# Ternary feed-forward layers around a tanh recurrence and guided trajectory mixing

A Trainium2 kernel in raw Bass, and a series of changes to it. Each change is traced through the code, then its result is given.

The kernel keeps 32 tiles of 128 rows (32 time steps of 4 sequences) in X and handles them in rounds r, each cut into 32 recurrence steps k. In a step the tensor engine adds the recurrent products to a PSUM bank Z, the scalar engine takes the tanh into h_hi and HF, and the vector engine stores the remainder h_lo, ordered by z_ready, h_ready and hlo_ready. Between the steps, the fill functions of the engines carry four tiles at different stages: pre (feed-forward and input product), first (second feed-forward), traj (trajectory and guides) and last (window sum and final norm). The pool engine computes the square roots and some elementwise products. Nearly every value has its own semaphore, raised once per tile and awaited with the tile's count n_pre, n_a, n_b or n_c.

## The inputs

The reference program's inputs, by name, type and shape:

~~~text
L0_attn_x: float32 [4, 1024, 128]
L0_attn_Wi: float32 [128, 128]
L0_attn_bi: float32 [128]
L0_attn_Wh: float32 [128, 128]
L0_attn_bh: float32 [128]
L0_ffn_w_up: float32 [512, 128]
L0_ffn_w_down: float32 [128, 512]
L1_attn_guidance_trajectories: float32 [64, 128]
L1_ffn_attn_mask: bool [512, 512]
L1_ffn_Wg: float32 [128, 16]
L1_ffn_Wq: float32 [16, 128, 64]
L1_ffn_bq: float32 [16, 64]
L1_ffn_Wkv: float32 [16, 128, 128]
L1_ffn_bkv: float32 [16, 128]
L1_ffn_Wo: float32 [16, 64, 128]
L1_ffn_bo: float32 [128]
L1_ffn_ln_g: float32 [128]
L1_ffn_ln_b: float32 [128]
~~~

## The kernel

This version passes the check below. Parts that the changes do not touch are left out, as marked.

~~~python
import math
from contextlib import ExitStack
import concourse.bass as bass
from concourse import mybir
fp32 = mybir.dt.float32
fp16 = mybir.dt.float16
bf16 = mybir.dt.bfloat16
ALU = mybir.AluOpType
ACT = mybir.ActivationFunctionType
P = 128
BATCH = 4
TIME = 1024
D = 128
FF = 512
BLOCKS = FF // P
STEPS = P // BATCH
TILES = TIME * BATCH // P
GUIDES = 64
WINDOW = 8
LN_EPS = 1e-5
RMS_EPS = 1e-8
MAG_EPS = 1e-6
WSUM_EPS = 1e-8
GUIDE = 0.4
LO = 2048.0
FIRST_LOOP, END_LOOP = 4, 30
def build(nc, x, wup_t, wdown_t, wi_t, wh_t, b_i, b_h, guides, ln_g, ln_b, ident32, ident16, diag_mask,
          window_mats, window_eps, out):
    ctx = ExitStack()
    with ctx:
        def sb(name, shape, dt=fp32):
            return ctx.enter_context(nc.sbuf_tensor(name, shape, dt))
        def bank(name, dt=fp32):
            return ctx.enter_context(nc.psum_tensor(name, [P, 512], dt))
        def sem(name):
            return ctx.enter_context(nc.semaphore(name))
        X = sb("X", [P, TILES * D])
        up_w = sb("up_w", [P, FF], fp16)
        down_w = sb("down_w", [P, BLOCKS * D], fp16)
        wh_parts = sb("wh_parts", [P, 3, P], bf16)
        wi_parts = sb("wi_parts", [P, 3, P], bf16)
        bias_parts = sb("bias_parts", [P, P], bf16)
        ones16 = sb("ones16", [P, P], bf16)
        ones32 = sb("ones32", [P, P])
        id32 = sb("id32", [P, P])
        id16 = sb("id16", [P, P], fp16)
        dmask = sb("dmask", [P, 2 * P])
# ... lines 48 to 73 left out
        F = {}
# ... lines 75 to 110 left out
        Z = [bank("Z0"), bank("Z1")]
        HF = bank("HF")
        U = [bank("U0"), bank("U1")]
        T = bank("T")
        DN = bank("DN")
        A = bank("A")
        S = {}
# ... lines 118 to 134 left out
        def after(eng, name, n):
            if isinstance(n, int) and n <= 0:
                return
            eng.wait_ge(S[name], n)
        def tile_of(t):
            return X[:, bass.ds(t * D, D)]
        def stages(r):
            if isinstance(r, int):
                return (r + 1 < TILES, 0 <= r - 1 < TILES, 0 <= r - 2 < TILES, 0 <= r - 3 < TILES)
            return True, True, True, True
        def pre_count(r):
            return min(r + 2, TILES) if isinstance(r, int) else r + 2
        @block.sync
        def _(sp):
# ... lines 149 to 172 left out
            sp.dma_start(id16[:], ident16).then_inc(S["in_c"], 16)
            sp.dma_start(weps[:], window_eps).then_inc(S["in_c"], 16)
            sp.dma_start(wmats[:], window_mats).then_inc(S["in_c"], 16)
            for c in range(4):
# ... lines 177 to 188 left out
        def _(pool):
            nc.gpsimd.memset(p_half[:], 0.5).then_inc(S["pconst"], 1)
            nc.gpsimd.memset(p_mhalf[:], -0.5).then_inc(S["pconst"], 1)
            pool.wait_ge(S["pconst"], 2)
            def g_low(s, n, half):
                f = F[s]
                after(pool, s + f"g{half}", n)
                b = slice(2 * half, 2 * half + 2)
                nc.gpsimd.tensor_tensor(
                    f["g_parts"][:, b, 1, :], f["g"][:, half * 256:half * 256 + 256].rearrange("p (b c) -> p b c", b=2),
                    f["g_parts"][:, b, 0, :], ALU.subtract).then_inc(S[s + f"glo{half}"], 1)
            def root(dst, src, exponent, need, made, n):
                after(pool, need, n)
                nc.gpsimd.tensor_tensor(dst, src, exponent, ALU.pow).then_inc(S[made], 1)
            def fill(r, par):
                pre, first, traj, last = stages(r)
                n_pre, n_a, n_b, n_c = r + 2, r, r - 1, r - 2
                if pre:
                    root(F["pre"]["sd"][:], F["pre"]["mv"][:, 1:3], p_half[:], "preve", "presd", n_pre)
                if first:
                    root(F["post"]["sd"][:], F["post"]["mv"][:, 1:3], p_half[:], "postve", "postsd", n_a)
                if traj:
                    root(e_r[:], e_mv[:, 2:3], p_mhalf[:], "eve", "er", n_b)
                if pre:
                    g_low("pre", n_pre, 0)
                    g_low("pre", n_pre, 1)
                if traj:
                    root(mag[:], mag2[:], p_half[:, 0:1], "mag2", "mag", n_b)
                if last:
                    root(N2["r"][:], N2["mv"][:, 2:3], p_mhalf[:], "n2ve", "n2r", n_c)
                    nc.gpsimd.tensor_tensor(N2["xb"][:], x5[:], half_b[:], ALU.add).then_inc(S["n2xb"], 1)
                if traj:
                    after(pool, "c1", n_b)
                    after(pool, "unit", n_b)
                    after(pool, "v", n_b - 1)
                    nc.gpsimd.tensor_tensor(vn[:], unit[:], c1[:].to_broadcast([P, D]), ALU.mult).then_inc(S["vn"], 1)
                if last:
                    after(pool, "n2u", n_c)
                    nc.gpsimd.tensor_tensor(N2["ug"][:], N2["u"][:], half_g[:], ALU.mult).then_inc(S["n2ug"], 1)
                if isinstance(r, int) and r == 0:
                    root(gsm[:, 2:3], gsm[:, 0:1], p_half[0:GUIDES, 0:1], "gprep", "gps", 2)
                if pre:
                    root(F["pre"]["rms"][:], F["pre"]["ss"][:], p_half[:, 0:1], "press", "prerms", n_pre)
                if isinstance(r, int) and r == 0:
                    root(gscale[:], gmax2[:], p_half[:, 0:1], "gprep", "gps", 6)
                if first:
                    g_low("post", n_a, 0)
                    g_low("post", n_a, 1)
                if pre:
                    root(ln_r[:], ln_mv[:, 2:3], p_mhalf[:], "lnve", "lnr", n_pre)
                if first:
                    root(F["post"]["rms"][:], F["post"]["ss"][:], p_half[:, 0:1], "postss", "postrms", n_a)
                    root(N1["r"][:], N1["mv"][:, 2:3], p_mhalf[:], "n1ve", "n1r", n_a)
                    if isinstance(r, int):
                        after(pool, "lnready", 2)
                    nc.gpsimd.tensor_tensor(N1["xb"][:], x3[:], half_b[:], ALU.add).then_inc(S["n1xb"], 1)
                    after(pool, "n1u", n_a)
                    nc.gpsimd.tensor_tensor(N1["ug"][:], N1["u"][:], half_g[:], ALU.mult).then_inc(S["n1ug"], 1)
            fill(-1, 1)
            for r in range(FIRST_LOOP):
                fill(r, r % 2)
            with pool.Fori(FIRST_LOOP, END_LOOP, 2) as r:
                fill(r, 0)
                fill(r + 1, 1)
# ... lines 253 to 255 left out
        def _(act):
            def step(r, par, k):
                cols = slice(BATCH * k, BATCH * k + BATCH)
                act.wait_ge(z_ready, r * STEPS + (k + 1))
                nc.scalar.activation(h_hi[par][:, cols], Z[par][:, cols], ACT.Tanh)
                nc.scalar.activation(HF[:, cols], Z[par][:, cols], ACT.Tanh).then_inc(h_ready, 1)
            def high(dst, src, need, made, n, scale=1.0):
                after(act, need, n)
                nc.scalar.activation(dst, src, ACT.Copy, scale=scale).then_inc(S[made], 1)
            def gelu_high(s, n, half):
                after(act, s + f"up{half}", n)
                after(act, s + "gram", n - 1)
                nc.scalar.activation(F[s]["g_parts"][:, 2 * half:2 * half + 2, 0, :],
                                     U[half][:, 0:256].rearrange("p (b c) -> p b c", b=2), ACT.Gelu)
            def gelu_full(s, n, half):
                after(act, s + f"glo{half}", n - 1)
                nc.scalar.activation(F[s]["g"][:, half * 256:half * 256 + 256], U[half][:, 0:256],
                                     ACT.Gelu).then_inc(S[s + f"g{half}"], 1)
            def fill(r, par, k):
                pre, first, traj, last = stages(r)
                n_pre, n_a, n_b, n_c = r + 2, r, r - 1, r - 2
                if k == 6 and pre:
                    high(F["pre"]["a_hi"][:], T[:, 0:P], "prexsT", "prea_hi", n_pre)
                if k == 8 and pre:
                    gelu_high("pre", n_pre, 0)
                if k == 9 and pre:
                    gelu_full("pre", n_pre, 0)
                    gelu_high("pre", n_pre, 1)
                if k == 10:
                    if pre:
                        gelu_full("pre", n_pre, 1)
                    if first:
                        high(F["post"]["a_hi"][:], T[:, 0:P], "postxsT", "posta_hi", n_a)
                if k == 11 and traj:
                    after(act, "diff", n_b)
                    nc.scalar.activation(sq_junk[:], diff[:], ACT.Square, accum_out=mag2[:]).then_inc(S["mag2"], 1)
                if k == 12 and traj:
                    after(act, "mag", n_b)
                    after(act, "v", n_b - 1)
                    nc.scalar.activation(mw[:], mag[:], ACT.Tanh, scale=2.0).then_inc(S["mw"], 1)
                if k == 15 and traj:
                    high(u_hi[:], T[:, 0:P], "unitT", "uhi", n_b)
                if k == 17 and first:
                    gelu_high("post", n_a, 0)
                if k == 18 and first:
                    gelu_full("post", n_a, 0)
                    gelu_high("post", n_a, 1)
                if k == 19:
                    if first:
                        gelu_full("post", n_a, 1)
                    if traj:
                        after(act, "dots", n_b)
                        nc.scalar.activation(th[:], A[0:GUIDES, 0:P], ACT.Tanh).then_inc(S["th"], 1)
                if k == 24 and pre:
                    high(xn_hi[:], T[:, 0:P], "xnT", "xnhi", n_pre)
                if k == 25 and traj:
                    high(ex_hi[:], ex[:], "ex", "exhi", n_b)
                if k == 31 and traj:
                    after(act, "win", n_b - 1)
                    high(v_hi[par][:], v[:], "v", "vhi", n_b, 1.0 / LO)
            def iteration(r, par, rnn=True):
                for k in range(STEPS):
                    if rnn:
                        step(r, par, k)
                    fill(r, par, k)
            act.dma_start(rw32[:, 0, :], wi_t).then_inc(S["in_r"], 16)
            act.dma_start(rw32[:, 1, :], wh_t).then_inc(S["in_r"], 16)
            act.wait_ge(S["memset"], 1)
            for i in range(3):
                act.dma_start(rbias[32 * i:32 * i + 1, 0, :], b_i).then_inc(S["in_b"], 16)
                act.dma_start(rbias[32 * i:32 * i + 1, 1, :], b_h).then_inc(S["in_b"], 16)
            act.dma_start(g32[:], guides).then_inc(S["in_g"], 16)
            act.dma_start(half_g[:], ln_g.partition_broadcast(P)).then_inc(S["in_ln"], 16)
            act.dma_start(half_b[:], ln_b.partition_broadcast(P)).then_inc(S["in_ln"], 16)
            act.wait_ge(S["in_w"], 32)
            for i in range(2):
                nc.scalar.activation(wtmp[:, i, :], w32[:, i, :], ACT.Abs,
                                     accum_out=absum[:, i:i + 1]).then_inc(S["abs"], 1)
            iteration(-1, 1, rnn=False)
            for r in range(FIRST_LOOP):
# ... lines 336 to 344 left out
        def _(dve):
            def step(r, par, k):
                cols = slice(BATCH * k, BATCH * k + BATCH)
                dve.wait_ge(h_ready, r * STEPS + (k + 1))
                nc.vector.tensor_tensor(h_lo[par][:, cols], HF[:, cols], h_hi[par][:, cols],
                                        ALU.subtract).then_inc(hlo_ready, 1)
            def stats(dst, src, made):
                nc.vector.bn_stats(dst, src).then_inc(S[made], 1)
            def aggr(dst, src, need, made, n):
                after(dve, need, n)
                dve.sem_inc(S["passed"], 1)
                nc.vector.bn_aggr(dst, src).then_inc(S[made], 1)
            def add_eps(mv, need, made, n):
                after(dve, need, n)
                nc.vector.tensor_scalar(mv[:, 2:3], mv[:, 1:2], LN_EPS, None, ALU.add).then_inc(S[made], 1)
            def double_norm_eps(mv, need, made, n):
                after(dve, need, n)
                nc.vector.tensor_scalar(mv[:, 2:3], mv[:, 1:2], 1.0 + LN_EPS, LN_EPS * LN_EPS,
                                        ALU.mult, ALU.add).then_inc(S[made], 1)
            def normalise(dst, src, mv, scale, need, made, n):
                after(dve, need, n)
                nc.vector.tensor_scalar(dst, src, mv[:, 0:1], scale, ALU.subtract, ALU.mult).then_inc(S[made], 1)
            def low(dst, src, hi, need, made, n):
                after(dve, need, n)
                nc.vector.tensor_tensor(dst, src, hi, ALU.subtract).then_inc(S[made], 1)
            def ffn_den(s, n):
                f = F[s]
                after(dve, s + "sd", n)
                nc.vector.scalar_tensor_tensor(f["den"][:], f["sd"][:, 1:2], RMS_EPS, f["sd"][:, 0:1],
                                               ALU.mult, ALU.add).then_inc(S[s + "den"], 1)
            def ffn_scale(s, n):
                f = F[s]
                after(dve, s + "den", n)
                nc.vector.reciprocal(f["scale"][:], f["den"][:]).then_inc(S[s + "scale"], 1)
            def sum_squares(s, n):
                f = F[s]
                after(dve, s + "gram", n)
                nc.vector.scalar_tensor_tensor(f["junk"][:], DN[:, P:3 * P], 1.0, dmask[:], ALU.mult, ALU.mult,
                                               accum_out=f["ss"][:]).then_inc(S[s + "ss"], 1)
            def out_den(s, n):
                f = F[s]
                after(dve, s + "rms", n)
                nc.vector.tensor_scalar(f["rden"][:], f["rms"][:], 2.0 / math.sqrt(FF), 2.0 * RMS_EPS,
                                        ALU.mult, ALU.add).then_inc(S[s + "rden"], 1)
            def out_scale(s, n):
                f = F[s]
                after(dve, s + "rden", n)
                nc.vector.reciprocal(f["rs"][:], f["rden"][:]).then_inc(S[s + "rs"], 1)
            def ffn_out(s, n, dst, res):
                f = F[s]
                after(dve, s + "rs", n)
                nc.vector.scalar_tensor_tensor(dst, DN[:, 0:P], f["rs"][:], res, ALU.mult,
                                               ALU.add).then_inc(S[s + "y"], 1)
            def fill(r, par, k):
                pre, first, traj, last = stages(r)
# ... lines 400 to 402 left out
                if k == 0:
                    if pre:
                        stats(fp["bn"][:], tile_of(r + 1), "prebn")
                    if last:
                        after(dve, "vhi", n_c)
                        nc.vector.scalar_tensor_tensor(v_lo[pc][:], v_hi[pc][:], -LO, v[:], ALU.mult,
                                                       ALU.add).then_inc(S["vlo"], 1)
                    if pre:
                        aggr(fp["mv"][:, 0:2], fp["bn"][:], "prebn", "premv", n_pre)
                if k == 1:
                    if pre:
                        add_eps(fp["mv"], "premv", "preve", n_pre)
                    if first:
                        after(dve, "hT", n_a)
                        nc.vector.tensor_tensor(x2[pa][:], T[:, 0:P], x1[pa][:], ALU.add).then_inc(S["x2"], 1)
                        after(dve, "x2", n_a)
                        stats(fa["bn"][:], x2[pa][:], "postbn")
                if k == 2:
                    if first:
                        aggr(fa["mv"][:, 0:2], fa["bn"][:], "postbn", "postmv", n_a)
                    if traj:
                        after(dve, "n1ug", n_b)
                        after(dve, "n1xb", n_b)
                        nc.vector.tensor_tensor(x4[pb][:], N1["ug"][:], N1["xb"][:], ALU.add).then_inc(S["x4"], 1)
                    if first:
                        add_eps(fa["mv"], "postmv", "postve", n_a)
                    if traj:
                        after(dve, "x4", n_b)
                        stats(e_bn[:], x4[pb][:], "ebn")
                if k == 3:
                    if traj:
                        aggr(e_mv[:, 0:2], e_bn[:], "ebn", "emv", n_b)
                    if pre:
                        ffn_den("pre", n_pre)
                    if traj:
                        add_eps(e_mv, "emv", "eve", n_b)
                    if pre:
                        ffn_scale("pre", n_pre)
                if k == 4:
                    if pre:
                        normalise(fp["xs"][:], tile_of(r + 1), fp["mv"], fp["scale"][:], "prescale", "prexs", n_pre)
                    if first:
                        ffn_den("post", n_a)
                    if first:
                        ffn_scale("post", n_a)
                if k == 5:
                    if first:
                        normalise(fa["xs"][:], x2[pa][:], fa["mv"], fa["scale"][:], "postscale", "postxs", n_a)
                    if traj:
                        normalise(emb[pb][:], x4[pb][:], e_mv, e_r[:], "er", "emb", n_b)
                    if last:
                        after(dve, "win", n_c)
                        e_col = 1 if isinstance(r, int) and r == 3 else 0
                        nc.vector.tensor_tensor(wden[:], A[:, D:D + 1], weps[:, e_col:e_col + 1],
                                                ALU.max).then_inc(S["wden"], 1)
                if k == 6:
                    if last:
                        after(dve, "wden", n_c)
                        nc.vector.reciprocal(wrec[:], wden[:]).then_inc(S["wrec"], 1)
                        after(dve, "wrec", n_c)
                        nc.vector.tensor_tensor(wscale[:], wrec[:], gscale[:], ALU.mult).then_inc(S["wscale"], 1)
                    if pre:
                        low(fp["a_lo"][:], T[:, 0:P], fp["a_hi"][:], "prea_hi", "prea_lo", n_pre)
                if k == 7 and last:
                    after(dve, "wscale", n_c)
                    nc.vector.scalar_tensor_tensor(x5[:], A[:, 0:D], wscale[:], x4[pc][:], ALU.mult,
                                                   ALU.add).then_inc(S["x5"], 1)
                if k == 8 and last:
                    after(dve, "x5", n_c)
                    stats(N2["bn"][:], x5[:], "n2bn")
                if k == 10:
                    if traj:
                        after(dve, "shift", 32 * n_b)
                        nc.vector.tensor_tensor(diff[:], emb[pb][:], emb_before[:], ALU.subtract).then_inc(S["diff"], 1)
                    if first:
                        low(fa["a_lo"][:], T[:, 0:P], fa["a_hi"][:], "posta_hi", "posta_lo", n_a)
                if k == 11 and last:
                    aggr(N2["mv"][:, 0:2], N2["bn"][:], "n2bn", "n2mv", n_c)
                    double_norm_eps(N2["mv"], "n2mv", "n2ve", n_c)
                if k == 14 and last:
                    normalise(N2["u"][:], x5[:], N2["mv"], N2["r"][:], "n2r", "n2u", n_c)
                if k == 17 and last:
                    after(dve, "n2ug", n_c)
                    after(dve, "n2xb", n_c)
                    nc.vector.tensor_tensor(tile_of(r - 3), N2["ug"][:], N2["xb"][:], ALU.add).then_inc(S["x6"], 1)
                if k == 12 and traj:
                    after(dve, "mag", n_b)
                    nc.vector.tensor_scalar(magc[:], mag[:], MAG_EPS, None, ALU.max).then_inc(S["magc"], 1)
                    after(dve, "magc", n_b)
                    nc.vector.reciprocal(irec[:], magc[:]).then_inc(S["irec"], 1)
                    after(dve, "irec", n_b)
                    nc.vector.scalar_tensor_tensor(imag[:], mag[:], MAG_EPS, irec[:], ALU.is_gt,
                                                   ALU.mult).then_inc(S["imag"], 1)
                if k == 13 and traj:
                    after(dve, "mw", n_b)
                    nc.vector.tensor_tensor(mwg[:], mw[:], igscale[:], ALU.mult).then_inc(S["mwg"], 1)
                    after(dve, "imag", n_b)
                    after(dve, "vn", n_b - 1)
                    nc.vector.tensor_scalar(unit[:], diff[:], imag[:], None, ALU.mult).then_inc(S["unit"], 1)
                    after(dve, "mwg", n_b)
                    nc.vector.tensor_scalar(c1[:], mwg[:], (1.0 - GUIDE) * LO, None, ALU.mult).then_inc(S["c1"], 1)
                if k == 15 and traj:
                    low(u_lo[:], T[:, 0:P], u_hi[:], "uhi", "ulo", n_b)
# ... lines 506 to 514 left out
                if k == 20:
                    if pre:
                        aggr(ln_mv[:, 0:2], ln_bn[:], "lnbn", "lnmv", n_pre)
                    if traj:
                        after(dve, "th", n_b)
                        nc.vector.tensor_scalar(omt[:], th[:], -1.0, 1.0, ALU.mult, ALU.add).then_inc(S["omt"], 1)
                    if pre:
                        add_eps(ln_mv, "lnmv", "lnve", n_pre)
                if k in (21, 23) and traj:
                    half = (k - 21) // 2
                    c = slice(half * P // 2, (half + 1) * P // 2)
                    after(dve, "omt", n_b)
                    nc.vector.reciprocal(rec[:, c], omt[:, c]).then_inc(S[f"rec{half}"], 1)
                if k == 22 and pre:
                    normalise(xn[:], x1[1 - par][:], ln_mv, ln_r[:], "lnr", "xn", n_pre)
                if k == 24:
                    if traj:
                        after(dve, "rec1", n_b)
                        nc.vector.scalar_tensor_tensor(ex[:], th[:], 1.0, rec[:], ALU.add,
                                                       ALU.mult).then_inc(S["ex"], 1)
                    if pre:
                        low(xn_lo[:], T[:, 0:P], xn_hi[:], "xnhi", "xnlo", n_pre)
# ... lines 537 to 543 left out
                if k == 28:
                    if first:
                        ffn_out("post", n_a, x3[:], x2[pa][:])
                    if traj:
                        after(dve, "infl", n_b)
                        nc.vector.reciprocal(rsum[:], A[:, D:D + 1]).then_inc(S["rsum"], 1)
                    if first:
                        after(dve, "posty", n_a)
                        stats(N1["bn"][:], x3[:], "n1bn")
                if k == 29:
                    if first:
                        aggr(N1["mv"][:, 0:2], N1["bn"][:], "n1bn", "n1mv", n_a)
                    if traj:
                        after(dve, "rsum", n_b)
                        nc.vector.tensor_scalar(c2[:], rsum[:], mw[:], GUIDE * LO, ALU.mult,
                                                ALU.mult).then_inc(S["c2"], 1)
                    if first:
                        double_norm_eps(N1["mv"], "n1mv", "n1ve", n_a)
                if k == 30 and traj:
                    after(dve, "c2", n_b)
                    after(dve, "vn", n_b)
                    nc.vector.scalar_tensor_tensor(v[:, 0:D], A[:, 0:D], c2[:], vn[:], ALU.mult, ALU.add)
                    nc.vector.tensor_scalar(v[:, D:D + 1], mw[:], LO, None, ALU.mult).then_inc(S["v"], 1)
                if k == 30 and first:
                    normalise(N1["u"][:], x3[:], N1["mv"], N1["r"][:], "n1r", "n1u", n_a)
            def iteration(r, par, rnn=True):
                for k in range(STEPS):
                    if rnn:
                        step(r, par, k)
                    if isinstance(r, int) and r == -1:
                        first_tile(k)
                    if isinstance(r, int) and r == 0:
                        prepare_guides(k)
                    fill(r, par, k)
            done = [0]
            def chain(instruction):
                done[0] += 1
                instruction.then_inc(S["parts"], 1)
                dve.wait_ge(S["parts"], done[0])
            def ternary_weights():
                dve.wait_ge(S["thr_sum"], 1)
                chain(nc.vector.tensor_scalar(thr[:, 0:2], A[:, 0:2], 0.5 / (FF * D), None, ALU.mult))
                chain(nc.vector.tensor_scalar(thr[:, 2:4], A[:, 0:2], -0.5 / (FF * D), None, ALU.mult))
                dve.wait_ge(S["abs"], 2)
                for i, w in enumerate((up_w, down_w)):
                    chain(nc.vector.tensor_scalar(wtmp[:, i, :], w32[:, i, :], thr[:, 2 + i:3 + i], None, ALU.is_lt))
                    nc.vector.scalar_tensor_tensor(w[:], w32[:, i, :], thr[:, i:i + 1], wtmp[:, i, :], ALU.is_gt,
                                                   ALU.subtract).then_inc(S["tern"], 1)
            def recurrent_weights():
                dve.wait_ge(S["in_r"], 32)
                for w, i in ((wi_parts, 0), (wh_parts, 1)):
                    chain(nc.vector.tensor_copy(w[:, 0, :], rw32[:, i, :]))
                    chain(nc.vector.tensor_tensor(rtmp[:, i, :], rw32[:, i, :], w[:, 0, :], ALU.subtract))
                    chain(nc.vector.tensor_copy(w[:, 1, :], rtmp[:, i, :]))
                    chain(nc.vector.tensor_tensor(w[:, 2, :], rtmp[:, i, :], w[:, 1, :], ALU.subtract))
                dve.wait_ge(S["in_b"], 96)
                chain(nc.vector.tensor_tensor(rbias[:, 0, :], rbias[:, 0, :], rbias[:, 1, :], ALU.add))
                chain(nc.vector.tensor_copy(rbias_p[:, 0, :], rbias[:, 0, :]))
                chain(nc.vector.tensor_tensor(rbias[:, 1, :], rbias[:, 0, :], rbias_p[:, 0, :], ALU.subtract))
                chain(nc.vector.tensor_copy(rbias_p[:, 1, :], rbias[:, 1, :]))
                chain(nc.vector.tensor_tensor(rbias_p[:, 2, :], rbias[:, 1, :], rbias_p[:, 1, :], ALU.subtract))
                for i in range(3):
                    nc.vector.tensor_copy(bias_parts[32 * i:32 * i + 1, :],
                                          rbias_p[32 * i:32 * i + 1, i, :]).then_inc(S["tern"], 1)
            def first_tile(k):
                if k == 0:
                    dve.wait_ge(S["in_x0"], 16)
                if k == 5:
                    ternary_weights()
                if k == 11:
                    recurrent_weights()
                if k == 16:
                    dve.wait_ge(S["in_c"], 80)
            def prepare_guides(k):
                if k == 0:
                    dve.wait_ge(S["in_x"], 64)
                if k == 10:
                    dve.wait_ge(S["in_g"], 16)
                    nc.vector.tensor_tensor(gwork[:], g32[:], g32[:], ALU.mult).then_inc(S["gprep"], 1)
                if k == 11:
                    dve.wait_ge(S["gprep"], 1)
# ... lines 625 to 627 left out
                if k == 13:
                    dve.wait_ge(S["in_ln"], 32)
                    nc.vector.tensor_scalar(half_g[:], half_g[:], 0.5, None, ALU.mult).then_inc(S["lnready"], 1)
                    nc.vector.tensor_scalar(half_b[:], half_b[:], 0.5, None, ALU.mult).then_inc(S["lnready"], 1)
                if k == 14:
                    dve.wait_ge(S["gpe"], 1)
                    nc.vector.reduce_max(gone[0:1, 0:1], A[0:1, 0:GUIDES], mybir.AxisListType.X).then_inc(S["gprep"], 1)
                if k == 15:
                    dve.wait_ge(S["gprep"], 4)
                    nc.vector.tensor_scalar(gone[0:1, 1:2], gone[0:1, 0:1], 1.0, None, ALU.max).then_inc(S["gprep"], 1)
                if k == 18:
                    dve.wait_ge(S["gpe"], 2)
                    nc.vector.tensor_copy(gmax2[:], A[:, 64:65]).then_inc(S["gprep"], 1)
                if k == 22:
                    dve.wait_ge(S["gps"], 2)
                    nc.vector.reciprocal(igscale[:], gscale[:]).then_inc(S["gprep"], 1)
                    nc.vector.tensor_scalar(gsm[:, 3:4], gsm[:, 2:3], RMS_EPS, None, ALU.max).then_inc(S["gprep"], 1)
                if k == 25:
                    dve.wait_ge(S["gprep"], 8)
                    nc.vector.reciprocal(gsm[:, 4:5], gsm[:, 3:4]).then_inc(S["gprep"], 1)
                    nc.vector.tensor_scalar(gval[:], g32[:], igscale[0:GUIDES, :], None, ALU.mult).then_inc(S["gprep"], 1)
                if k == 26:
                    dve.wait_ge(S["gprep"], 10)
                    nc.vector.tensor_scalar(gwork[:], g32[:], gsm[:, 4:5], None, ALU.mult).then_inc(S["gprep"], 1)
                    nc.vector.tensor_copy(guide_val[:, 0, 0:D], gval[:]).then_inc(S["gprep"], 1)
                if k == 28:
# ... lines 654 to 666 left out
            nc.vector.memset(rbias[:], 0.0).then_inc(S["memset"], 1)
            nc.vector.memset(ones16[:], 1.0).then_inc(S["ones"], 1)
            nc.vector.memset(bias_parts[:], 0.0).then_inc(S["ones"], 1)
            dve.wait_ge(S["ones"], 3)
            iteration(-1, 1, rnn=False)
# ... lines 672 to 681 left out
        def _(pe):
            def mm(dst, stationary, moving, start, stop):
                return nc.tensor.matmul(dst, stationary, moving, start=start, stop=stop, skip_group_check=True)
            def high_step(r, par, k):
                cols = slice(BATCH * k, BATCH * k + BATCH)
                before = slice(cols.start - BATCH, cols.start) if k else slice(P - BATCH, P)
                src = h_hi[par if k else 1 - par]
                pe.wait_ge(h_ready, r * STEPS + k)
                for part in (2, 1, 0):
                    mm(Z[par][:, cols], wh_parts[:, part, :], src[:, before], False, False)
            def low_step(r, par, k):
                cols = slice(BATCH * k, BATCH * k + BATCH)
                before = slice(cols.start - BATCH, cols.start) if k else slice(P - BATCH, P)
                src = h_lo[par if k else 1 - par]
                pe.wait_ge(hlo_ready, r * STEPS + k)
                mm(Z[par][:, cols], wh_parts[:, 1, :], src[:, before], False, False)
                mm(Z[par][:, cols], wh_parts[:, 0, :], src[:, before], False, True).then_inc(z_ready, 1)
            def clip(n):
                return min(n, TILES) if isinstance(n, int) else n
            def free(bank_readers):
                for i, (name, n) in enumerate(bank_readers):
                    if i == 0 or isinstance(n, int):
                        after(pe, name, clip(n))
            def up(s, n, i, readers):
                b, part = i // 2, i % 2
                if i == 0:
                    after(pe, s + "a_lo", n)
                if i in (0, 4):
                    free([(name + str(i // 4), m) for name, m in readers])
                a = F[s]["a_lo" if part else "a_hi"]
                last = mm(U[b // 2][:, (b % 2) * P:(b % 2) * P + P], up_w[:, b * P:b * P + P], a[:], part == 0, part == 1)
                if i in (3, 7):
                    last.then_inc(S[s + f"up{i // 4}"], 1)
            def down(s, n, i, readers):
                b, part = i // 2, i % 2
                if i == 0:
                    free(readers)
                if i in (0, 4):
                    after(pe, s + f"glo{i // 4}", n)
                mm(DN[:, 0:P], F[s]["g_parts"][:, b, part, :], down_w[:, b * D:b * D + D], i == 0, i == 7)
            def gram(s, b):
                g = F[s]["g_parts"]
                last = mm(DN[:, P:3 * P], g[:, b, 0, :], g[:, b, :, :].rearrange("p a c -> p (a c)"), b == 0,
                          b == BLOCKS - 1)
                if b == BLOCKS - 1:
                    last.then_inc(S[s + "gram"], 1)
            def transpose(src, need, made, n, readers):
                free(readers)
                after(pe, need, n)
                nc.tensor.transpose(T[:, 0:P], src, id32[:]).then_inc(S[made], 1)
            def input_product(n, par, i):
                if i == 0:
                    after(pe, "xnlo", n)
                w, a = [(wi_parts[:, 0, :], xn_hi[:]), (wi_parts[:, 0, :], xn_lo[:]), (wi_parts[:, 1, :], xn_hi[:]),
                        (wi_parts[:, 1, :], xn_lo[:]), (wi_parts[:, 2, :], xn_hi[:]), (bias_parts[:], ones16[:])][i]
                last = mm(Z[1 - par][:, 0:P], w, a, i == 0, False)
                if isinstance(n, int) and n == 1 and i == 5:
                    last.then_inc(z_ready, 1)
            def middle(r, par, k):
                pre, first, traj, last = stages(r)
                if k in (7, 8) and pre:
                    up("pre", r + 2, 4 * (k - 7), [("postg", r - 1)])
                if k in (11, 12) and pre:
                    down("pre", r + 2, 3 + 4 * (k - 11), None)
                if k in (16, 17) and first:
                    up("post", r, 4 * (k - 16), [("preg", r + 2)])
                if k in (20, 21) and first:
                    down("post", r, 4 * (k - 20), [("prey", r + 2)])
                if k in (25, 26) and pre:
                    input_product(r + 2, par, 4 * (k - 25))
            def fill(r, par, k):
                pre, first, traj, last = stages(r)
                pa, pb, pc = 1 - par, par, 1 - par
                if k == 0 and first:
# ... lines 756 to 758 left out
                    mm(T[:, 0:P], h_hi[pa][:], id16[:], True, False)
                    mm(T[:, 0:P], h_lo[pa][:], id16[:], False, True).then_inc(S["hT"], 1)
                if k == 1 and last:
                    after(pe, "vlo", r - 2)
# ... lines 763 to 765 left out
                    if not whole:
                        mm(A[:, 0:D + 1], wmats[:, 2, :], v_hi[1 - pc][:], False, False)
                        done = mm(A[:, 0:D + 1], wmats[:, 3, :], v_lo[1 - pc][:], False, True)
                    done.then_inc(S["win"], 1)
                if k == 5 and pre:
                    transpose(F["pre"]["xs"][:], "prexs", "prexsT", r + 2, [("x2", r), ("xnlo", r + 1), ("ulo", r - 2)])
# ... lines 772 to 795 left out
                if k == 18 and traj:
# ... lines 797 to 801 left out
                    mm(A[0:GUIDES, 0:P], guide_hat[:, 0, :], u_lo[:], False, False)
                    mm(A[0:GUIDES, 0:P], guide_hat[:, 1, :], u_hi[:], False, True).then_inc(S["dots"], 1)
                if k in (20, 21) and first:
                    for i in range(1, 4):
# ... lines 806 to 808 left out
                    gram("post", k - 21)
                if k == 23 and pre:
                    transpose(xn[:], "xn", "xnT", r + 2, [("ulo", r - 1), ("posta_lo", r), ("prea_lo", r + 2)])
                if k == 25 and pre:
                    for i in (1, 2, 3):
                        input_product(r + 2, par, i)
                if k == 26 and pre:
                    input_product(r + 2, par, 5)
                if k == 27 and traj:
                    after(pe, "exlo", r - 1)
                    mm(A[:, 0:D + 1], ex_hi[:], guide_val[:, 0, :], True, False)
                    mm(A[:, 0:D + 1], ex_hi[:], guide_val[:, 1, :], False, False)
                    mm(A[:, 0:D + 1], ex_lo[:], guide_val[:, 0, :], False, True).then_inc(S["infl"], 1)
                if isinstance(r, int) and r == -1 and k == 5:
                    pe.wait_ge(S["abs"], 2)
                    pe.wait_ge(S["ones"], 3)
                    mm(A[:, 0:2], ones32[:], absum[:], True, True).then_inc(S["thr_sum"], 1)
                    pe.wait_ge(S["tern"], 2)
                if isinstance(r, int) and r == -1 and k == 24:
                    pe.wait_ge(S["tern"], 5)
                if isinstance(r, int) and r == 0 and k == 13:
                    pe.wait_ge(S["gprep"], 3)
                    nc.tensor.transpose(A[0:1, 0:GUIDES], gsm[:, 1:2], id32[0:GUIDES, 0:GUIDES]).then_inc(S["gpe"], 1)
                if isinstance(r, int) and r == 0 and k == 16:
                    pe.wait_ge(S["gprep"], 5)
                    mm(A[:, 64:65], ones32[0:1, :], gone[0:1, 1:2], True, True).then_inc(S["gpe"], 1)
                if isinstance(r, int) and r == 0 and k == 27:
                    pe.wait_ge(S["gprep"], 11)
                    nc.tensor.transpose(A[:, 0:GUIDES], gwork[:], id32[0:GUIDES, 0:GUIDES]).then_inc(S["gpe"], 1)
            def iteration(r, par, rnn=True):
                for k in range(STEPS):
                    step_needs_h = rnn and not (isinstance(r, int) and r == 0 and k == 0)
                    if step_needs_h:
                        high_step(r, par, k)
                    if k:
                        middle(r, par, k - 1)
                    if step_needs_h:
                        low_step(r, par, k)
                    if k:
                        fill(r, par, k - 1)
            pe.wait_ge(S["in_c"], 80)
            iteration(-1, 1, rnn=False)
            for r in range(FIRST_LOOP):
# ... lines 852 to 882 left out
def kernel(**inputs):
# ... lines 884 to 888 left out
    mats, eps = window_constants()
    eye = np.eye(P, dtype=np.float32)
    arrays = {
        "x": tokens,
        "w_up_t": np.ascontiguousarray(np.asarray(inputs["L0_ffn_w_up"]).T),
        "w_down_t": np.ascontiguousarray(np.asarray(inputs["L0_ffn_w_down"]).T),
        "w_i_t": np.ascontiguousarray(np.asarray(inputs["L0_attn_Wi"]).T),
        "w_h_t": np.ascontiguousarray(np.asarray(inputs["L0_attn_Wh"]).T),
        "b_i": np.asarray(inputs["L0_attn_bi"]).reshape(1, P),
        "b_h": np.asarray(inputs["L0_attn_bh"]).reshape(1, P),
        "guides": np.asarray(inputs["L1_attn_guidance_trajectories"]),
        "ln_g": np.asarray(inputs["L1_ffn_ln_g"]),
        "ln_b": np.asarray(inputs["L1_ffn_ln_b"]),
        "ident32": eye,
        "ident16": eye.astype(np.float16),
        "diag_mask": np.concatenate([eye, 2 * eye], axis=1),
# ... lines 905 to 908 left out
    args = [nc.dram_tensor(n, a.shape, mybir.dt.from_np(a.dtype), kind="ExternalInput").ap() for n, a in arrays.items()]
    out = nc.dram_tensor("result", (TIME * BATCH, D), fp32, kind="ExternalOutput").ap()
# ... lines 911 to 915 left out
~~~

## The check

Each version is built for the chip and then run in the instruction-level simulator with its race detector on. The run must end, and the outputs must be finite and agree with the reference within bounds. A version can fail by a data race (a PSUM bank conflict among them), a semaphore race, a deadlock, NaN or inf, wrong values, a read of memory that it has not written, or a refusal by the build. The simulator fills memory that was never written with NaN and refuses most reads of bytes that still belong to an earlier tile.

## Change 1, to the kernel above

~~~diff
--- before.py
+++ after.py
@@ -209,22 +209,18 @@
                     root(F["post"]["sd"][:], F["post"]["mv"][:, 1:3], p_half[:], "postve", "postsd", n_a)
                 if traj:
                     root(e_r[:], e_mv[:, 2:3], p_mhalf[:], "eve", "er", n_b)
+                if last:
+                    root(N2["r"][:], N2["mv"][:, 2:3], p_mhalf[:], "n2ve", "n2r", n_c)
+                    nc.gpsimd.tensor_tensor(N2["xb"][:], x5[:], half_b[:], ALU.add).then_inc(S["n2xb"], 1)
                 if pre:
                     g_low("pre", n_pre, 0)
                     g_low("pre", n_pre, 1)
                 if traj:
                     root(mag[:], mag2[:], p_half[:, 0:1], "mag2", "mag", n_b)
-                if last:
-                    root(N2["r"][:], N2["mv"][:, 2:3], p_mhalf[:], "n2ve", "n2r", n_c)
-                    nc.gpsimd.tensor_tensor(N2["xb"][:], x5[:], half_b[:], ALU.add).then_inc(S["n2xb"], 1)
-                if traj:
                     after(pool, "c1", n_b)
                     after(pool, "unit", n_b)
                     after(pool, "v", n_b - 1)
                     nc.gpsimd.tensor_tensor(vn[:], unit[:], c1[:].to_broadcast([P, D]), ALU.mult).then_inc(S["vn"], 1)
-                if last:
-                    after(pool, "n2u", n_c)
-                    nc.gpsimd.tensor_tensor(N2["ug"][:], N2["u"][:], half_g[:], ALU.mult).then_inc(S["n2ug"], 1)
                 if isinstance(r, int) and r == 0:
                     root(gsm[:, 2:3], gsm[:, 0:1], p_half[0:GUIDES, 0:1], "gprep", "gps", 2)
                 if pre:
@@ -242,8 +238,6 @@
                     if isinstance(r, int):
                         after(pool, "lnready", 2)
                     nc.gpsimd.tensor_tensor(N1["xb"][:], x3[:], half_b[:], ALU.add).then_inc(S["n1xb"], 1)
-                    after(pool, "n1u", n_a)
-                    nc.gpsimd.tensor_tensor(N1["ug"][:], N1["u"][:], half_g[:], ALU.mult).then_inc(S["n1ug"], 1)
             fill(-1, 1)
             for r in range(FIRST_LOOP):
                 fill(r, r % 2)
@@ -284,11 +278,11 @@
                 if k == 10:
                     if pre:
                         gelu_full("pre", n_pre, 1)
+                    if traj:
+                        after(act, "diff", n_b)
+                        nc.scalar.activation(sq_junk[:], diff[:], ACT.Square, accum_out=mag2[:]).then_inc(S["mag2"], 1)
                     if first:
                         high(F["post"]["a_hi"][:], T[:, 0:P], "postxsT", "posta_hi", n_a)
-                if k == 11 and traj:
-                    after(act, "diff", n_b)
-                    nc.scalar.activation(sq_junk[:], diff[:], ACT.Square, accum_out=mag2[:]).then_inc(S["mag2"], 1)
                 if k == 12 and traj:
                     after(act, "mag", n_b)
                     after(act, "v", n_b - 1)
@@ -432,17 +426,32 @@
                 if k == 3:
                     if traj:
                         aggr(e_mv[:, 0:2], e_bn[:], "ebn", "emv", n_b)
+                    if last:
+                        after(dve, "win", n_c)
+                        e_col = 1 if isinstance(r, int) and r == 3 else 0
+                        nc.vector.tensor_tensor(wden[:], A[:, D:D + 1], weps[:, e_col:e_col + 1],
+                                                ALU.max).then_inc(S["wden"], 1)
                     if pre:
                         ffn_den("pre", n_pre)
                     if traj:
                         add_eps(e_mv, "emv", "eve", n_b)
+                    if last:
+                        after(dve, "wden", n_c)
+                        nc.vector.reciprocal(wrec[:], wden[:]).then_inc(S["wrec"], 1)
                     if pre:
                         ffn_scale("pre", n_pre)
+                    if last:
+                        after(dve, "wrec", n_c)
+                        nc.vector.tensor_tensor(wscale[:], wrec[:], gscale[:], ALU.mult).then_inc(S["wscale"], 1)
                 if k == 4:
                     if pre:
                         normalise(fp["xs"][:], tile_of(r + 1), fp["mv"], fp["scale"][:], "prescale", "prexs", n_pre)
                     if first:
                         ffn_den("post", n_a)
+                    if last:
+                        after(dve, "wscale", n_c)
+                        nc.vector.scalar_tensor_tensor(x5[:], A[:, 0:D], wscale[:], x4[pc][:], ALU.mult,
+                                                       ALU.add).then_inc(S["x5"], 1)
                     if first:
                         ffn_scale("post", n_a)
                 if k == 5:
@@ -474,14 +483,13 @@
                     if traj:
                         after(dve, "shift", 32 * n_b)
                         nc.vector.tensor_tensor(diff[:], emb[pb][:], emb_before[:], ALU.subtract).then_inc(S["diff"], 1)
+                if k == 10:
+                    if last:
+                        after(dve, "n2u", n_c)
+                        nc.vector.tensor_tensor(N2["ug"][:], N2["u"][:], half_g[:], ALU.mult).then_inc(S["n2ug"], 1)
                     if first:
                         low(fa["a_lo"][:], T[:, 0:P], fa["a_hi"][:], "posta_hi", "posta_lo", n_a)
                 if k == 11 and last:
-                    aggr(N2["mv"][:, 0:2], N2["bn"][:], "n2bn", "n2mv", n_c)
-                    double_norm_eps(N2["mv"], "n2mv", "n2ve", n_c)
-                if k == 14 and last:
-                    normalise(N2["u"][:], x5[:], N2["mv"], N2["r"][:], "n2r", "n2u", n_c)
-                if k == 17 and last:
                     after(dve, "n2ug", n_c)
                     after(dve, "n2xb", n_c)
                     nc.vector.tensor_tensor(tile_of(r - 3), N2["ug"][:], N2["xb"][:], ALU.add).then_inc(S["x6"], 1)
@@ -564,8 +572,12 @@
                     after(dve, "vn", n_b)
                     nc.vector.scalar_tensor_tensor(v[:, 0:D], A[:, 0:D], c2[:], vn[:], ALU.mult, ALU.add)
                     nc.vector.tensor_scalar(v[:, D:D + 1], mw[:], LO, None, ALU.mult).then_inc(S["v"], 1)
-                if k == 30 and first:
+                if k == 31 and first:
                     normalise(N1["u"][:], x3[:], N1["mv"], N1["r"][:], "n1r", "n1u", n_a)
+                    after(dve, "n1u", n_a)
+                    if isinstance(r, int):
+                        after(dve, "lnready", 2)
+                    nc.vector.tensor_tensor(N1["ug"][:], N1["u"][:], half_g[:], ALU.mult).then_inc(S["n1ug"], 1)
             def iteration(r, par, rnn=True):
                 for k in range(STEPS):
                     if rnn:
~~~

The change moves several N2 and N1 operations, gives both ug products to the vector engine, runs the Square into mag2 ahead of posta_hi, and adds wden, wrec, wscale and x5 work at k == 3 and k == 4. Two things are to be checked: whether n2ve and n2u each keep a producer for their waits, and whether wden, wrec, wscale and x5 are incremented once per tile.

`double_norm_eps(N2["mv"], "n2mv", "n2ve", n_c)` and the `normalise` that signals n2u are printed once each, and the diff deletes both. In round 3, the first with `last`, n_c is 1, so the pool engine parks for n2ve at 1 and nothing raises it; n2u has no producer either. The park stands behind the roots for presd, postsd and er, so the vector engine still gets through k == 5.

The old lines for wden, wrec, wscale and x5 at k == 5 to 7 stay, so each count rises twice per tile. In round 3 the max at k == 3 brings wden to 1, and the max at k == 5 writes wden again. The reciprocal at k == 6 waits for 1, long met. Step 6's h_ready wait reaches back only to step 5's h_lo, issued before that second max.

The Trainium skill, "VectorE: DVE Perf Modes", says the drain makes no same-engine read-after-write safe. The read of wden is unordered, and it comes before the stall is complete. Both maxima are equal, so a chip would suffer only from the missing n2ve and n2u.

Verdict: it fails with a data race.

Result: the version failed with a data race.

~~~text
RaceCondition: Single-core race (core 0)
READ(wden) without proper synchronization with prior op WRITE(wden) which is DVE instruction #291, but this READ is only synchronized with DVE instructions through #288.
Prior Instruction I-2282 : DVE TensorTensor wait:S[win]>=1 out=[dt.float32@wden_set:[[1, 128], [1, 1]]] in=[dt.float32@A_set+128:[[512, 128], [1, 1]], dt.float32@weps_set+1:[[2, 128], [1, 1]]] op=AluOpType.max  update:S[wden]++1
Current Instruction I-2286 : DVE Reciprocal wait:S[wden]>=1 out=[dt.float32@wrec_set:[[1, 128], [1, 1]]] in=[dt.float32@wden_set:[[1, 128], [1, 1]]]  update:S[wrec]++1
~~~

## Change 2, to the kernel above

~~~diff
--- before.py
+++ after.py
@@ -22,6 +22,7 @@
 MAG_EPS = 1e-6
 WSUM_EPS = 1e-8
 GUIDE = 0.4
+HALF_MAX = 65504.0
 LO = 2048.0
 FIRST_LOOP, END_LOOP = 4, 30
 def build(nc, x, wup_t, wdown_t, wi_t, wh_t, b_i, b_h, guides, ln_g, ln_b, ident32, ident16, diag_mask,
@@ -38,6 +39,7 @@
         up_w = sb("up_w", [P, FF], fp16)
         down_w = sb("down_w", [P, BLOCKS * D], fp16)
         wh_parts = sb("wh_parts", [P, 3, P], bf16)
+        wh_low = sb("wh_low", [P, P], fp16)
         wi_parts = sb("wi_parts", [P, 3, P], bf16)
         bias_parts = sb("bias_parts", [P, P], bf16)
         ones16 = sb("ones16", [P, P], bf16)
@@ -596,6 +598,8 @@
                     chain(nc.vector.tensor_tensor(rtmp[:, i, :], rw32[:, i, :], w[:, 0, :], ALU.subtract))
                     chain(nc.vector.tensor_copy(w[:, 1, :], rtmp[:, i, :]))
                     chain(nc.vector.tensor_tensor(w[:, 2, :], rtmp[:, i, :], w[:, 1, :], ALU.subtract))
+                nc.vector.tensor_scalar(wh_low[:], rw32[:, 1, :], HALF_MAX, -HALF_MAX, ALU.min,
+                                        ALU.max).then_inc(S["tern"], 1)
                 dve.wait_ge(S["in_b"], 96)
                 chain(nc.vector.tensor_tensor(rbias[:, 0, :], rbias[:, 0, :], rbias[:, 1, :], ALU.add))
                 chain(nc.vector.tensor_copy(rbias_p[:, 0, :], rbias[:, 0, :]))
@@ -693,9 +697,9 @@
                 cols = slice(BATCH * k, BATCH * k + BATCH)
                 before = slice(cols.start - BATCH, cols.start) if k else slice(P - BATCH, P)
                 src = h_lo[par if k else 1 - par]
+                nc.tensor.ldweights(wh_low[:])
                 pe.wait_ge(hlo_ready, r * STEPS + k)
-                mm(Z[par][:, cols], wh_parts[:, 1, :], src[:, before], False, False)
-                mm(Z[par][:, cols], wh_parts[:, 0, :], src[:, before], False, True).then_inc(z_ready, 1)
+                mm(Z[par][:, cols], wh_low[:], src[:, before], False, True).then_inc(z_ready, 1)
             def clip(n):
                 return min(n, TILES) if isinstance(n, int) else n
             def free(bank_readers):
@@ -825,7 +829,7 @@
                     mm(A[:, 0:2], ones32[:], absum[:], True, True).then_inc(S["thr_sum"], 1)
                     pe.wait_ge(S["tern"], 2)
                 if isinstance(r, int) and r == -1 and k == 24:
-                    pe.wait_ge(S["tern"], 5)
+                    pe.wait_ge(S["tern"], 6)
                 if isinstance(r, int) and r == 0 and k == 13:
                     pe.wait_ge(S["gprep"], 3)
                     nc.tensor.transpose(A[0:1, 0:GUIDES], gsm[:, 1:2], id32[0:GUIDES, 0:GUIDES]).then_inc(S["gpe"], 1)
~~~

The change builds wh_low, a clamped fp16 copy of the recurrent weights, and low_step uses it in one product after an explicit ldweights, in place of two products with wh_parts. Two things are to be checked: whether the counts of tern order the write of wh_low before its first read, and whether the single product adds the needed low part to Z within the bounds.

`tern` is raised twice in `ternary_weights`, once by the `tensor_scalar` into wh_low and three times by the bias copies, which makes 6. The tensor engine waits for 6 at k == 24 of round -1, so all six writers have finished. The source rw32 is complete by `dve.wait_ge(S["in_r"], 32)`, two loads of 16. The first `nc.tensor.ldweights(wh_low[:])` stands in round 0 at k = 1, since `step_needs_h` is false before it. It precedes the hlo_ready wait but reads only wh_low, which nothing rewrites.

The product keeps start False, so it adds to the Z that input_product opened, and z_ready still rises once per step. wh_low is the whole weight in fp16, off by at most 2^-11 of its value in the normal range. It multiplies h_lo, the remainder after rounding tanh to the 16-bit h_hi, at most 2^-8 of h even in bf16, so the error is at most near 2^-19 of the product. h_hi still meets all three parts, and h_lo already meets both bf16 wh_parts and fp16 id16.

Verdict: it passes the check.

Result: the version passed the check.

## Change 3, to the kernel above

~~~diff
--- before.py
+++ after.py
@@ -284,11 +284,11 @@
                 if k == 10:
                     if pre:
                         gelu_full("pre", n_pre, 1)
+                    if traj:
+                        after(act, "diff", n_b)
+                        nc.scalar.activation(sq_junk[:], diff[:], ACT.Square, accum_out=mag2[:]).then_inc(S["mag2"], 1)
                     if first:
                         high(F["post"]["a_hi"][:], T[:, 0:P], "postxsT", "posta_hi", n_a)
-                if k == 11 and traj:
-                    after(act, "diff", n_b)
-                    nc.scalar.activation(sq_junk[:], diff[:], ACT.Square, accum_out=mag2[:]).then_inc(S["mag2"], 1)
                 if k == 12 and traj:
                     after(act, "mag", n_b)
                     after(act, "v", n_b - 1)
~~~

The change moves the scalar engine's Square of diff into mag2 from k == 11 to k == 10, ahead of the copy that signals posta_hi. Two things are to be checked: whether diff can be produced without anything that waits for posta_hi of the same round, and whether the pool engine has read the previous mag2 before the Square overwrites it.

On the vector engine at k == 10, diff stands ahead of the `low` that waits for posta_hi. It subtracts emb_before, awaited through shift (whose producer is left out), from emb[pb]; emb[pb] is made at k == 5 after er, and er comes from the pool root that follows eve of k == 3. To reach k == 10 the vector engine needs h_ready at r * 32 + 11, which the scalar engine's step 10 raises before its fill, and prea_hi, issued at k == 6. None of these printed inputs stands behind the Square or posta_hi, so the scalar engine's wait for diff closes no circle.

The pool engine reads mag2 in `root(mag[:], mag2[:], p_half[:, 0:1], "mag2", "mag", n_b)`, and mag rises when that root completes. At k == 12 of every round with `traj`, the scalar engine passes `after(act, "mag", n_b)`. The next Square stands at k == 10 of the following round, behind that wait on the same engine. So the old mag2 has been read, and the earlier write of sq_junk has finished through the same chain. In its own round the Square still precedes k == 12, so mag has its producer.

Verdict: it passes the check.

Result: the version passed the check.

## Change 4, on top of change 3

~~~diff
--- before.py
+++ after.py
@@ -432,6 +432,11 @@
                 if k == 3:
                     if traj:
                         aggr(e_mv[:, 0:2], e_bn[:], "ebn", "emv", n_b)
+                    if last:
+                        after(dve, "win", n_c)
+                        e_col = 1 if isinstance(r, int) and r == 3 else 0
+                        nc.vector.tensor_tensor(wden[:], A[:, D:D + 1], weps[:, e_col:e_col + 1],
+                                                ALU.max).then_inc(S["wden"], 1)
                     if pre:
                         ffn_den("pre", n_pre)
                     if traj:
~~~

The change adds, in the vector engine's fill at k == 3, a wait on win and a max of A[:, D:D + 1] and weps into wden. Two things are to be checked: whether the wait on wden for n_c at k == 6 covers the last write of wden before the reciprocal, and whether A holds the window sums of tile n_c at k == 3.

The max into wden at k == 5 stays, so wden is written twice and its semaphore raised twice per tile. `last` first holds in round 3, where n_c is 1. The max at k == 3 brings the count to 1. The max at k == 5 writes wden again and will bring it to 2. The reciprocal at k == 6 waits for 1, which the first max has met. Between the second max and the reciprocal lies only step 6, whose h_ready wait leads back through z_ready to `pe.wait_ge(hlo_ready, r * STEPS + k)`. That is the h_lo subtract of step 5, issued before the second max, so no wait covers that write when the reciprocal reads wden.

A is filled by the products that signal win in the tensor engine's fill at k == 1, and no product into A is printed between there and k == 5. Both maxima thus read finished window sums and the same column of weps. They store the same value, so a chip would not be harmed; the check's ordering rule is what the read breaks.

Verdict: it fails with a data race.

Result: the version failed with a data race.

~~~text
RaceCondition: Single-core race (core 0)
READ(wden) without proper synchronization with prior op WRITE(wden) which is DVE instruction #286, but this READ is only synchronized with DVE instructions through #283.
Prior Instruction I-2302 : DVE TensorTensor wait:S[win]>=1 out=[dt.float32@wden_set:[[1, 128], [1, 1]]] in=[dt.float32@A_set+128:[[512, 128], [1, 1]], dt.float32@weps_set+1:[[2, 128], [1, 1]]] op=AluOpType.max  update:S[wden]++1
Current Instruction I-2306 : DVE Reciprocal wait:S[wden]>=1 out=[dt.float32@wrec_set:[[1, 128], [1, 1]]] in=[dt.float32@wden_set:[[1, 128], [1, 1]]]  update:S[wrec]++1
~~~
